# A change to a kernel

A Trainium2 kernel in raw Bass. Each change is traced through the code before it is run; then its result is given, and at the end why.

## The inputs

From the reference program:

~~~python
kernel_name = 'mk_pixart_seq_d4_seqx_r8_1edab1'
~~~

The reference program's inputs, by name, type and shape:

~~~text
x: float32 [16, 128, 128]
cond_1024: float32 [16, 128]
ctx_1024: float32 [16, 77, 128]
mask_BxS2_bf1: bool [16, 77]
mask_SxS_bk0: bool [128, 128]
L0_xcond_adaLN_W: float32 [128, 1152]
L0_xcond_adaLN_b: float32 [1152]
L0_xcond_norm1_w: float32 [128]
L0_xcond_qkv_W: float32 [128, 384]
L0_xcond_attn_out_W: float32 [128, 128]
L0_xcond_normc_w: float32 [128]
L0_xcond_cq_W: float32 [128, 128]
L0_xcond_ck_W: float32 [128, 128]
L0_xcond_cv_W: float32 [128, 128]
L0_xcond_co_W: float32 [128, 128]
L0_xcond_norm2_w: float32 [128]
L0_xcond_mlp_W1: float32 [128, 512]
L0_xcond_mlp_b1: float32 [512]
L0_xcond_mlp_W2: float32 [512, 128]
L0_xcond_mlp_b2: float32 [128]
L1_xcond_Wq: float32 [128, 128]
L1_xcond_bq: float32 [128]
L1_xcond_Wkv: float32 [128, 256]
L1_xcond_bkv: float32 [256]
L1_xcond_Wp: float32 [128, 128]
L1_xcond_bp: float32 [128]
L1_xcond_Wss_q: float32 [128, 256]
L1_xcond_bss_q: float32 [256]
L1_xcond_Wss_kv: float32 [128, 256]
L1_xcond_bss_kv: float32 [256]
L2_xcond_ada_w: float32 [128, 768]
L2_xcond_ada_b: float32 [768]
L2_xcond_qkv_w: float32 [128, 384]
L2_xcond_qkv_b: float32 [384]
L2_xcond_self_o_w: float32 [128, 128]
L2_xcond_self_o_b: float32 [128]
L2_xcond_norm2_g: float32 [128]
L2_xcond_norm2_b: float32 [128]
L2_xcond_q_w: float32 [128, 128]
L2_xcond_q_b: float32 [128]
L2_xcond_kv_w: float32 [128, 256]
L2_xcond_kv_b: float32 [256]
L2_xcond_cross_o_w: float32 [128, 128]
L2_xcond_cross_o_b: float32 [128]
L2_xcond_mlp_w1: float32 [128, 512]
L2_xcond_mlp_b1: float32 [512]
L2_xcond_mlp_w2: float32 [512, 128]
L2_xcond_mlp_b2: float32 [128]
L3_xcond_ln_gamma: float32 [128]
L3_xcond_ln_beta: float32 [128]
L3_xcond_Wq: float32 [128, 128]
L3_xcond_Wk: float32 [128, 128]
L3_xcond_Wv: float32 [128, 128]
L3_xcond_router_W: float32 [384, 3]
L3_xcond_router_b: float32 [3]
L3_xcond_e_w1: float32 [3, 384, 256]
L3_xcond_e_b1: float32 [3, 256]
L3_xcond_e_w2: float32 [3, 256, 128]
L3_xcond_e_b2: float32 [3, 128]
L3_xcond_gate_w1: float32 [384, 128]
L3_xcond_gate_b1: float32 [128]
L3_xcond_gate_w2: float32 [128, 128]
L3_xcond_gate_b2: float32 [128]
L3_xcond_out_w: float32 [128, 128]
L3_xcond_out_b: float32 [128]
~~~

## The kernel

This version passes the check below. Parts that the changes do not touch are left out, as marked.

~~~python
from contextlib import ExitStack
import numpy as np
import concourse.bass as bass
from concourse import mybir
F32 = mybir.dt.float32
BF16 = mybir.dt.bfloat16
U8 = mybir.dt.uint8
ACT = mybir.ActivationFunctionType
ALU = mybir.AluOpType
AX = mybir.AxisListType.X
B, T, D, C = 16, 128, 128, 77
H, HD = 16, 8
GB = 4
NS = B // GB
N = GB * T
NC = GB * C
HALF = T // 2
BIG = 2.0 ** 100
SCALE = float(HD) ** -0.5
S_PARTS = [("ada0", 9), ("ssq", 2), ("sskv", 2), ("ada2", 6), ("e1a", 6), ("g1a", 1)]
W_PARTS = [("qkv0", 3), ("wp1", 1), ("so2", 1), ("co2", 1), ("ck0", 1), ("cv0", 1), ("ao0", 1), ("cq0", 1),
           ("co0", 1), ("wkv1", 2), ("m10", 4), ("m20", 4), ("wq1", 1), ("qkv2", 3), ("q2", 1), ("kv2", 2),
           ("m12", 4), ("m22", 4), ("q3", 1), ("k3", 1), ("v3", 1), ("e1", 12), ("e2", 6), ("g1", 2), ("g2", 1),
           ("ow3", 1)]
NW_FIRST = 8
def block_table(parts):
    at, n = {}, 0
    for name, k in parts:
        at[name] = n
        n += k
    return at, n
S_AT, NSW = block_table(S_PARTS)
W_AT, NW = block_table(W_PARTS)
C_PARTS = [("modb", 21), ("n1", 1), ("nc", 1), ("n2", 1), ("g2", 1), ("b2", 1), ("gam", 1), ("bet", 1),
           ("bq1", 1), ("bk1", 1), ("bv1", 1), ("qb2", 1), ("kb2", 1), ("vb2", 1), ("cq2", 1), ("ck2", 1),
           ("cv2", 1), ("m10", 4), ("m12", 4), ("hmask", 16)]
C_AT, NCOL = block_table(C_PARTS)
T_ANCHOR, T_COND, NT = 18, 25, 26
MODS = ([(S_AT["ada0"] + c, 0) for c in (0, 1, 3, 4, 6, 7)] + [(S_AT["ssq"] + c, 1) for c in (0, 1)]
        + [(S_AT["sskv"] + c, 1) for c in (0, 1)] + [(S_AT["ada2"] + c, 1) for c in (0, 1, 3, 4)]
        + [(S_AT["e1a"] + c, 0) for c in range(6)] + [(S_AT["g1a"], 0)])
NORMS = [(0, 1, "n1"), (2, 3, "nc"), (4, 5, "n2"), (7, 6, None), (9, 8, None), (10, 11, None), None,
         (12, 13, None), None]
GATES = [(S_AT["ada0"] + 2, 0), (S_AT["ada0"] + 5, 0), (S_AT["ada0"] + 8, 0), (S_AT["ada2"] + 2, 1),
         (S_AT["ada2"] + 5, 1)]
NG = len(GATES)
R_M0, R_P1, R_S2, R_C2, R_M2, R_OUT, R_GATE, R_E = 0, 1, 2, 3, 4, 5, 6, 7
NR = 10
FOLDED = [(R_P1, "bv1", "wp1"), (R_S2, "vb2", "so2"), (R_C2, "cv2", "co2")]
NLN, NAT = 9, 5
ATT = [dict(kw=T, q="qkv0", k=1, v=2, bq=None, bk=None, o="ao0", row=None, gate=0),
# ... lines 52 to 55 left out
KBLK = [W_AT["qkv0"] + 1, W_AT["ck0"], W_AT["wkv1"], W_AT["qkv2"] + 1, W_AT["kv2"]]
VBLK = [W_AT["qkv0"] + 2, W_AT["cv0"], W_AT["wkv1"] + 1, W_AT["qkv2"] + 2, W_AT["kv2"] + 1]
X3_PARTS = ["q", "k", "v", "s", "pt", "ev", "lg", "lt"] + [f"h{c}" for c in range(7)] + ["e0", "e1", "e2", "rt", "g", "y"]
ORDER = [(0, 0), (0, 1), (1, 0), (0, 2), (1, 1), (2, 0), (0, 3), (1, 2), (2, 1), (3, 0),
         (1, 3), (2, 2), (3, 1), (4, 0), (2, 3), (3, 2), (4, 1), (3, 3), (4, 2), (4, 3)]
POS = {block: p for p, block in enumerate(ORDER)}
JOBS = len(ORDER) * GB
END = 16 * len(ORDER)
def along(*units):
    return [(share, u) for share, *us in units for u in us]
CHAINS = [
# ... lines 67 to 85 left out
TAILS = [(16 * 14, 16 * 18), (16 * 17, END + 16), (16 * 19, END + 60), (END + 16, END + 76)]
def chain_slots(k, s):
    if k == NAT:
        return TAILS[s]
    end = 16 * POS[k, s] - 6
    if k:
        return 16 * (POS[k - 1, s] + 1), end
    return max(16 * POS[k, s] - 28, 0), end
def values_slot(k, s):
    p = POS[k, s]
    before = [q for (_, s2), q in POS.items() if s2 % 2 == s % 2 and q < p]
    return 16 * (max(before) + 1) if before else 0
# ... lines 98 to 100 left out
        for k, chain in enumerate(CHAINS):
# ... lines 102 to 111 left out
PLACED = placed()
UNITS = [("B", u, 0) for _, u in CHAINS[0]] + [("START", None, None)]
# ... lines 114 to 123 left out
def lin_bank(st, s, job):
    return LIN_AT[(st, s, job)] % 2
def lin_turn(st, s, job):
    return LIN_AT[(st, s, job)] // 2 + 1
def order_of(s, *wanted):
    return [u[0] for kind, u, s2 in UNITS if kind == "B" and s2 == s and u in wanted]
def groups_of(unit):
    return [s for kind, u, s in UNITS if kind == "B" and u == unit]
GATED = ["o0", "o1", "m0", "o3", "m1", "x3"]
LN_ORDER = [[int(st[1:]) for st in order_of(s, *((f"l{k}", "stat") for k in range(NLN)))] for s in range(NS)]
GATED_ORDER = [order_of(s, *((st, "y") for st in GATED)) for s in range(NS)]
GATE_USES = [(u[0], s) for kind, u, s in UNITS if kind == "B" and u[1] == "y" and u[0] in GATED and u[0] != "x3"]
QB_ORDER = [(int(u[0][1:]), s) for kind, u, s in UNITS if kind == "B" and u[0][0] == "p" and u[1] == "q"]
NGB = 4
assert all(groups_of(("x3", part)) == groups_of(("x3", "s")) for part in X3_PARTS)
assert all(groups_of(("p0", part)) == list(range(NS)) for part in "kq")
def norm_turn(k, s):
    return LN_ORDER[s].index(k) + 1
def gated_turn(st, s):
    return GATED_ORDER[s].index(st) + 1
def job_turn(j, part=0, per=1):
    return j * per + part + 1
def job_of(j):
    return ORDER[j // GB] + (j % GB,)
def last_job(k, s):
    return POS[k, s] * GB + GB - 1
def x3_turn(s):
    return groups_of(("x3", "s")).index(s) + 1
def build(nc, x_in, ctx_in, ctxT_in, condT_in, ws_in, w_in, col_in, vcol_in, row_in, rw_in, rb_in, gb_in, mqk_in, mkq_in,
          mc_in, cos_in, sin_in, ident_in, ind_in, onesp_in, out):
    ctx = ExitStack()
    with ctx:
        def sb(name, shape, dt=F32):
            return ctx.enter_context(nc.sbuf_tensor(name, shape, dt))
        def ps(name, shape, dt=F32):
            return ctx.enter_context(nc.psum_tensor(name, shape, dt))
        def sem(name):
            return ctx.enter_context(nc.semaphore(name))
        lin = ps("lin", [128, 2, 512])
        big = ps("big", [128, 4, 512])
        avp = ps("avp", [128, 512])
        mtp = ps("mtp", [128, 1024], BF16)
        W = sb("W", [128, NW, 128])
# ... lines 167 to 176 left out
        ident = sb("ident", [128, 128])
# ... lines 178 to 184 left out
        onesp = sb("onesp", [128, 4, 32])
# ... lines 186 to 194 left out
        xs, ctxs, ctxT, mv, bst, rstd, xn, hT, qT, qb, kT, oT = [], [], [], [], [], [], [], [], [], [], [], []
        for s in range(NS):
# ... lines 197 to 206 left out
            kT.append(sb(f"kT{s}", [128, N]))
            oT.append(sb(f"oT{s}", [128, N]))
        ctx_t = [t[0:C].rearrange("p (b d) -> p b d", b=GB) for t in ctxs]
        ctxh = [t[:, 0:NC] for t in ctxs]
        Vp2 = [sb(f"Vp{i}", [128, GB, H, 32]) for i in range(2)]
        hid2 = [sb(f"hid{i}", [128, 7, N]) for i in range(2)]
        Vp, hid = ([pair[s % 2] for s in range(NS)] for pair in (Vp2, hid2))
        gring = sb("gring", [128, NGB, GB, 128])
        WS = hid[1][:].rearrange("p c n -> p (c n)")[:, 0:NSW * 128].rearrange("p (k d) -> p k d", d=128)
        row, row_left, row_left2 = (hid[0][0:NR, 4, i * D:(i + 1) * D] for i in range(3))
        row_part = sb("row_part", [NR, 3, D], BF16)
        vcol = hid[0][:, 5, 0:3 * NR].rearrange("p (c r) -> p c r", r=NR)
        mx3 = [sb(f"mx3{s}", [128, 4, GB]) for s in range(NS)]
        pr3 = [sb(f"pr3{s}", [128, 3, GB, 3]) for s in range(NS)]
        lgT = [qT[s][0:3, :] for s in range(NS)]
        qm = sb("qm", [128, 2, 4, T])
        kbm = sb("kbm", [128, 2, 4, 128], BF16)
        P = sb("P", [128, H, T])
        gbrow, grow = (P[0:B, i * NG:(i + 1) * NG, :].rearrange("p g d -> p (g d)") for i in range(2))
        mhl = sb("mhl", [128, 128], BF16)
        mT = sb("mT", [128, T], BF16)
        rden = sb("rden", [128, T])
        gdram = nc.dram_tensor("gate_rows", (B, NG * 128), F32, kind="Internal").ap()
        cond_in, consts_in, w_first_in, w_rest_in = (sem(n) for n in ("cond_in", "consts_in", "w_first_in", "w_rest_in"))
        gate_rows_out = sem("gate_rows_out")
        x_in_s = [sem(f"x_loaded{s}") for s in range(NS)]
        ctx_in_s = [sem(f"ctx_loaded{s}") for s in range(NS)]
        g_in = [sem(f"gates_loaded{i}") for i in range(NGB)]
        stored = [sem(f"stored{s}") for s in range(NS)]
        zeroed = sem("zeroed")
        silu_done = sem("silu_done")
        mods_done, modv_done, tab_done = sem("mods_done"), sem("modv_done"), sem("tab_done")
        mask_in = sem("mask_in")
        gates_mm, grow_done = sem("gates_mm"), sem("grow_done")
        setup_dve = sem("setup_dve")
        rows_done, rows_in = sem("rows_done"), sem("rows_in")
        bias_mm = sem("bias_mm")
        lin_full = [sem(f"lin_full{i}") for i in range(2)]
        lin_free = [sem(f"lin_free{i}") for i in range(2)]
        ln_bn, ln_stats, ln_eps, ln_rstd, ln_xn = ([sem(f"{n}{s}") for s in range(NS)] for n in (
            "ln_bn", "ln_stats", "ln_eps", "ln_rstd", "ln_xn"))
        rope_parts, rope_q, rope_k, qb_ready = (sem(n) for n in ("rope_parts", "rope_q", "rope_k", "qb_ready"))
        heads_ready = sem("heads_ready")
        qm_ready, kbm_ready = sem("qm_ready"), sem("kbm_ready")
        s_full, m_ready, mt_full, mt_ready = (sem(n) for n in (
            "s_full", "m_ready", "mt_full", "mt_ready"))
        st_full, st_free, av_full, rden_ready, av_free = (sem(n) for n in (
            "st_full", "st_free", "av_full", "rden_ready", "av_free"))
        x_ready = [sem(f"x_ready{s}") for s in range(NS)]
        x3_max, x3_neg, x3_sum, x3_rec, x3_p = (sem(n) for n in ("x3_max", "x3_neg", "x3_sum", "x3_rec", "x3_p"))
        r3_max, r3_exp, r3_sum, r3_rec, r3_p = (sem(n) for n in ("r3_max", "r3_exp", "r3_sum", "r3_rec", "r3_p"))
        NCOND, NCONST, NREST = 4, 13, 3
        gate_of = {"o0": 0, "o1": 1, "m0": 2, "o3": 3, "m1": 4}
        def wblk(name, k=0, n=1):
            a = W_AT[name] + k
            return W[:, a, :] if n == 1 else W[:, a:a + n, :]
        def c_(name, k=0):
            a = C_AT[name] + k
            return col[:, a:a + 1]
        def hold(eng):
            eng.nop(nofuse=True)
        def lin_ready(eng, st, s, job):
            eng.wait_ge(lin_full[lin_bank(st, s, job)], lin_turn(st, s, job))
        def lin_taken(eng, st, s, job):
            eng.wait_ge(lin_free[lin_bank(st, s, job)], lin_turn(st, s, job) + 1)
            hold(eng)
        def lin_ap(st, s, job, p=128):
            return lin[0:p, lin_bank(st, s, job), :]
        def diag(s, kw):
            v = Vp[s][0:kw]
            return bass.AP(tensor=v.tensor, offset=v.offset, ap=[list(v.ap[0]), [128, 16], [40, 4], [1, 8]])
        def res_ready(eng, st, s):
            before = {"l0": None, "l1": "o0", "l2": "o1", "l3": "m0", "l5": "o2", "l6": "o3", "l7": "o4", "l8": "m1"}[st]
            if before in GATED:
                eng.wait_ge(x_ready[s], gated_turn(before, s))
            elif before:
                lin_taken(eng, before, s, "y")
        block = ctx.enter_context(nc.Block())
        @block.sync
        def _(sp):
# ... lines 287 to 299 left out
            def gates(n):
                st, s = GATE_USES[n]
                g = gate_of[st]
                src = gdram[s * GB:(s + 1) * GB, g * 128:(g + 1) * 128]
                sp.dma_start(gring[:, n % NGB], src.partition_broadcast(128)).then_inc(g_in[n % NGB], 16)
# ... lines 305 to 307 left out
            used = 0
            for kind, u, s in UNITS:
                if kind == "B" and u[1] == "y" and u[0] in GATED:
                    sp.wait_ge(x_ready[s], gated_turn(u[0], s))
                    if u[0] == "x3":
                        sp.dma_start(out[:, s * GB:(s + 1) * GB, :], xs[s][:]).then_inc(stored[s], 16)
                    else:
                        used += 1
                        if used + NGB <= len(GATE_USES):
                            gates(used + NGB - 1)
            for s in range(NS):
                sp.wait_ge(stored[s], 16)
        @block.gpsimd
        def _(pool):
            nc.gpsimd.memset(mhalf[:], -0.5).then_inc(zeroed, 1)
            for i in range(2):
                nc.gpsimd.memset(Vp2[i][:], 0.0).then_inc(zeroed, 1)
            pool.wait_ge(heads_ready, 1)
            pool.wait_ge(zeroed, 3)
            def norm(k, s):
                t = C if k == 4 else 128
                eps = 1e-6 if k in (5, 6, 7) else 1e-5
                pool.wait_ge(ln_stats[s], norm_turn(k, s))
                hold(pool)
                nc.gpsimd.tensor_scalar(rstd[s][0:t, 0, :], mv[s][0:t, :, 1], eps, None, ALU.add).then_inc(ln_eps[s], 1)
                pool.wait_ge(ln_eps[s], norm_turn(k, s))
                nc.gpsimd.tensor_tensor(rstd[s][0:t, 1, :], rstd[s][0:t, 0, :], mhalf[0:t, :],
                                        ALU.pow).then_inc(ln_rstd[s], 1)
            mask = hm4[:].unsqueeze(2)
            def keys(j):
                a, s, b = job_of(j)
                kw = ATT[a]["kw"]
                if a == 0:
                    pool.wait_ge(rope_k, s + 1)
                else:
                    lin_taken(pool, f"p{a}", s, "k")
                if j >= 2:
                    pool.wait_ge(s_full, job_turn(j - 2, 1, 2))
                k = kT[s][:, b * kw:(b + 1) * kw].unsqueeze(1)
                nc.gpsimd.tensor_tensor(kbm[:, j % 2, :, 0:kw], k.broadcast_to([128, 4, kw]),
                                        mask.broadcast_to([128, 4, kw]), ALU.mult).then_inc(kbm_ready, 1)
            def queries(j):
                a, s, b = job_of(j)
                if a == 0:
                    pool.wait_ge(rope_q, s + 1)
                else:
                    lin_taken(pool, f"p{a}", s, "q")
                if j >= 2:
                    pool.wait_ge(st_full, job_turn(j - 2, 1, 2))
                q = qT[s][:, b * T:(b + 1) * T].unsqueeze(1)
                nc.gpsimd.tensor_tensor(qm[:, j % 2], q.broadcast_to([128, 4, T]),
                                        mask.broadcast_to([128, 4, T]), ALU.mult).then_inc(qm_ready, 1)
            for kind, u, s in UNITS:
                if kind == "START":
# ... lines 362 to 371 left out
        def _(act):
            act.wait_ge(cond_in, 16 * NCOND)
            nc.scalar.activation(scondT[:], condT[:], ACT.Silu).then_inc(silu_done, 1)
            act.dma_start(W[:, 0:NW_FIRST, :], w_in[:, 0:NW_FIRST, :]).then_inc(w_first_in, 16)
            for i in range(NREST):
                a, b = (NW_FIRST + (NW - NW_FIRST) * k // NREST for k in (i, i + 1))
                act.dma_start(W[:, a:b, :], w_in[:, a:b, :]).then_inc(w_rest_in, 16)
            act.wait_ge(grow_done, 1)
            act.dma_start(gdram, grow).then_inc(gate_rows_out, 16)
            act.wait_ge(rows_done, 1)
            for i in range(3):
                act.dma_start(rowb[i:i + 1], row_part[:, i, :]).then_inc(rows_in, 16)
            act.wait_ge(consts_in, 16 * NCONST)
            act.wait_ge(tab_done, 1)
            def copy_out(st, s, job, dst, src, bias=None):
                lin_ready(act, st, s, job)
                kw = {} if bias is None else {"bias": bias}
                nc.scalar.activation(dst, src, ACT.Identity, **kw).then_inc(lin_free[lin_bank(st, s, job)], 1)
            def norm(k, s):
                st, t = f"l{k}", (C if k == 4 else 128)
                lin_ready(act, st, s, "t")
                src = lin_ap(st, s, "t")
                dst = ctxh[s] if k == 4 else hT[s][:]
                for b in range(GB):
                    i = nc.scalar.activation(dst[:, b * t:(b + 1) * t], src[:, b * t:(b + 1) * t], ACT.Identity,
                                             bias=tab[:, 2 * k + 1, s * GB + b:s * GB + b + 1],
                                             scale=tab[:, 2 * k, s * GB + b:s * GB + b + 1])
                i.then_inc(lin_free[lin_bank(st, s, "t")], 1)
            def project(a, s, part):
                A, st = ATT[a], f"p{a}"
                if a > 0 and part != "v":
                    dst, n, bias = (qT, N, A["bq"]) if part == "q" else (kT, GB * A["kw"], A["bk"])
                    copy_out(st, s, part, dst[s][:, 0:n], lin_ap(st, s, part)[:, 0:n], c_(bias) if bias else None)
            def exps(j, half):
                a, s, b = job_of(j)
                act.wait_ge(st_full, job_turn(j, half, 2))
                hidden = {} if ATT[a]["kw"] == T else {
                    "bias": maskcol[:, s * GB + b:s * GB + b + 1] if a == 1 else padcol[:]}
                nc.scalar.activation(P[:, 8 * half:8 * half + 8, :],
                                     big[:, 2 * half:2 * half + 2, :].rearrange("p g (h q) -> p (g h) q", h=4),
                                     ACT.Exp, scale=SCALE, **hidden).then_inc(st_free, 1)
            def mlp(k, s, c):
                st = f"m{k}"
                lin_ready(act, st, s, f"h{c}")
                nc.scalar.activation(hid[s][:, c, :], lin_ap(st, s, f"h{c}"), ACT.Gelu_apprx_tanh,
                                     bias=c_("m10" if k == 0 else "m12", c)).then_inc(
                                         lin_free[lin_bank(st, s, f"h{c}")], 1)
            def mixture(s, part):
                st = "x3"
                if part == "k":
                    copy_out(st, s, "k", kT[s][:, 0:NC], lin_ap(st, s, "k")[:, 0:NC])
                elif part == "s":
                    act.wait_ge(x3_neg, x3_turn(s))
                    lin_ready(act, st, s, "s")
                    for b in range(GB):
                        i = nc.scalar.activation(xn[s][:, b, 0:C], lin_ap(st, s, "s")[:, b * C:(b + 1) * C], ACT.Exp,
# ... lines 428 to 433 left out
                elif part == "lt":
                    lin_taken(act, st, s, "lt")
                    nc.scalar.activation(pr3[s][:, 1], pr3[s][:, 0], ACT.Exp).then_inc(r3_exp, 1)
                elif part[0] == "h":
                    c = int(part[1:])
                    lin_ready(act, st, s, part)
                    for b in range(GB):
                        i = nc.scalar.activation(hid[s][:, c, b * T:(b + 1) * T],
# ... lines 442 to 444 left out
                elif part == "rt":
                    copy_out(st, s, "rt", oT[s][:], lin_ap(st, s, "rt"))
                elif part == "g":
                    lin_ready(act, st, s, "g")
                    nc.scalar.activation(hid[s][:, 5, :], lin_ap(st, s, "g"), ACT.Sigmoid).then_inc(
                        lin_free[lin_bank(st, s, "g")], 1)
            for kind, u, s in UNITS:
                if kind == "START":
                    act.wait_ge(gate_rows_out, 16)
                elif kind == "A" and s == 0:
                    exps(u, 0)
                    exps(u, 1)
                elif kind == "B":
                    st, part = u
                    k = int(st[1:])
                    if part == "t":
                        norm(k, s)
                    elif st[0] == "p":
                        project(k, s, part)
                    elif st[0] == "m" and part != "y":
                        mlp(k, s, int(part[1:]))
                    elif st == "x3":
                        mixture(s, part)
        @block.vector
        def _(dve):
            v = nc.vector
            n_setup = [0]
            def chain(i):
                n_setup[0] += 1
                i.then_inc(setup_dve, 1)
                dve.wait_ge(setup_dve, n_setup[0])
            v.memset(rowb[:], 0.0).then_inc(lin_free[0], 1)
            chain(v.memset(mcb[:], 0.0))
            v.memset(rden[:], 0.0).then_inc(lin_free[1], 1)
            v.memset(oneb[:], 1.0)
            chain(v.memset(mhl[:], 0.0))
            v.memset(mT[:], 0.0).then_inc(av_free, 1)
            v.memset(mhl[0:1, 0:1], 0.0).then_inc(st_free, 2)
            dve.wait_ge(consts_in, 16 * NCONST)
            dve.wait_ge(cond_in, 16 * NCOND)
            v.tensor_copy(identb[:], ident[:])
            v.tensor_reduce(hm4[:], col[:, C_AT["hmask"]:C_AT["hmask"] + H].rearrange("p (g h) -> p h g", h=4), AX,
                            ALU.add).then_inc(heads_ready, 1)
            chain(v.tensor_reduce(sel4[:], ident[:].rearrange("p (g c) -> p c g", c=32)[:, 0:4, :], AX, ALU.add))
            v.tensor_scalar(indb[:], sel4[:].unsqueeze(2).broadcast_to([128, 4, 128]), -1.0, None, ALU.mult)
            for dst, src in ((mqk, mqk8), (mkq, mkq8), (mcb[0:1, 0:B * C], mc8)):
                v.tensor_scalar(dst[:], src[:], -1.0, BIG, ALU.add, ALU.mult)
            chain(v.tensor_reduce(padcol[:], ident[:, C:128], AX, ALU.add))
            v.tensor_scalar(padcol[:], padcol[:], -4.0 * BIG, None, ALU.mult).then_inc(mask_in, 1)
            dve.wait_ge(mods_done, 1)
            v.tensor_scalar(maskcol[:], big[:, 3, 0:B], SCALE, padcol[:], ALU.mult, ALU.add)
            chain(v.tensor_tensor(modv[:], big[:, 0, 0:21 * B].rearrange("p (c b) -> p c b", b=B),
                                  col[:, 0:21].unsqueeze(2).broadcast_to([128, 21, B]), ALU.add))
            for k, site in enumerate(NORMS):
                if site is None:
                    for r, nm in enumerate(("g2", "b2") if k == 6 else ("gam", "bet")):
                        v.tensor_copy(tab[:, 2 * k + r, :], c_(nm).broadcast_to([128, B]))
                    continue
                shift, scale, wcol = site
                w = c_(wcol) if wcol else 1.0
                v.tensor_scalar(tab[:, 2 * k, :], modv[:, scale, :], 1.0, w, ALU.add, ALU.mult)
                v.tensor_copy(tab[:, 2 * k + 1, :], modv[:, shift, :])
            v.tensor_copy(tab[:, T_ANCHOR:T_ANCHOR + 7, :], modv[:, 14:21, :])
            chain(v.tensor_copy(tab[:, T_COND, :], condT[:]))
            dve.wait_ge(w_first_in, 16)
            for i in range(2):
                wv = wblk("qkv0", i).rearrange("p (h t j) -> p h t j", t=2, j=4)
                rv = Wrot[:, i, :].rearrange("p (h t j) -> p h t j", t=2, j=4)
                v.tensor_scalar(rv[:, :, 0, :], wv[:, :, 1, :], -1.0, None, ALU.mult)
                i_ = v.tensor_copy(rv[:, :, 1, :], wv[:, :, 0, :])
            i_.then_inc(tab_done, 1)
# ... lines 516 to 544 left out
            def apply(k, s):
                t = C if k == 4 else 128
                src = ctx_t[s] if k == 4 else xs[s]
                dve.wait_ge(ln_stats[s], norm_turn(k, s))
                dve.wait_ge(ln_rstd[s], norm_turn(k, s))
                for b in range(GB):
                    i = v.tensor_scalar((ctx_t if k == 4 else xn)[s][0:t, b, :], src[0:t, b, :], mv[s][0:t, b, 0:1],
                                        rstd[s][0:t, 1, b:b + 1], ALU.subtract, ALU.mult)
                i.then_inc(ln_xn[s], 1)
            def values(a, s):
                st, kw = f"p{a}", ATT[a]["kw"]
                earlier = [p for (_, s2), p in POS.items() if s2 % 2 == s % 2 and p < POS[a, s]]
                if earlier:
                    dve.wait_ge(av_full, job_turn(max(earlier) * GB + GB - 1))
                lin_ready(dve, st, s, "v")
                v.tensor_copy(diag(s, kw), lin_ap(st, s, "v", kw).rearrange(
                    "p (c h d) -> p c h d", h=4, d=8)).then_inc(lin_free[lin_bank(st, s, "v")], 1)
            def project(a, s, part):
# ... lines 563 to 566 left out
                if a == 0:
# ... lines 568 to 570 left out
                    for job, tbl, to in ((part + "a", cosT, dst), (part + "b", sinT, oT)):
                        lin_ready(dve, st, s, job)
                        v.tensor_tensor(to[s][:].rearrange("p (b t) -> p b t", b=GB),
                                        lin_ap(st, s, job).rearrange("p (b t) -> p b t", b=GB),
                                        tbl[:].unsqueeze(1).broadcast_to([128, GB, T]), ALU.mult).then_inc(
                                            lin_free[lin_bank(st, s, job)], 1)
                    lin_taken(dve, st, s, part + "a")
                    lin_taken(dve, st, s, part + "b")
                    v.tensor_tensor(dst[s][:], dst[s][:], oT[s][:], ALU.add).then_inc(done, 1)
                if part == "q":
                    if a == 0:
                        dve.wait_ge(rope_q, s + 1)
                    else:
                        lin_taken(dve, st, s, "q")
                    v.tensor_copy(qb[s][:], qT[s][:]).then_inc(qb_ready, 1)
            def maxima(j, half):
                kw = ATT[job_of(j)[0]]["kw"]
                dve.wait_ge(s_full, job_turn(j, half, 2))
                v.tensor_reduce(mhl[:].rearrange("p (g c) -> p g c", c=32)[:, 2 * half:2 * half + 2, 0:4],
                                big[:, 2 * half:2 * half + 2, 0:4 * kw].rearrange("p g (h k) -> p g h k", h=4), AX,
                                ALU.max).then_inc(m_ready, 1)
            def turned(j):
                dve.wait_ge(mt_full, job_turn(j))
                v.tensor_copy(mT[:], mtp[:, 0:T]).then_inc(mt_ready, 1)
            def normalise(j):
                _, s, b = job_of(j)
                n = job_turn(j)
                dve.wait_ge(av_full, n)
                v.reciprocal(rden[:], avp[:, T:2 * T]).then_inc(rden_ready, 1)
                dve.wait_ge(rden_ready, n)
                v.tensor_tensor(oT[s][:, b * T:(b + 1) * T], avp[:, 0:T], rden[:], ALU.mult).then_inc(av_free, 1)
            def add_result(st, s, gate):
                lin_ready(dve, st, s, "y")
                y = lin_ap(st, s, "y").rearrange("p (b d) -> p b d", b=GB)
                free = lin_free[lin_bank(st, s, "y")]
                if gate is None:
                    v.tensor_tensor(xs[s][:], xs[s][:], y, ALU.add).then_inc(free, 1)
                else:
                    gy = oT[s][:].rearrange("p (b d) -> p b d", b=GB)
                    v.tensor_tensor(gy, y, gate, ALU.mult).then_inc(free, 1)
                    lin_taken(dve, st, s, "y")
                    v.tensor_tensor(xs[s][:], xs[s][:], gy, ALU.add).then_inc(x_ready[s], 1)
            def mixture(s, part):
                st = "x3"
# ... lines 615 to 621 left out
                elif part == "s":
                    lin_ready(dve, st, s, "s")
                    v.tensor_reduce(mx3[s][:, 0, :], lin_ap(st, s, "s")[:, 0:NC].rearrange("p (b c) -> p b c", b=GB), AX,
                                    ALU.max).then_inc(x3_max, 1)
                    dve.wait_ge(x3_max, one)
                    v.tensor_scalar(mx3[s][:, 1, :], mx3[s][:, 0, :], -float(D) ** -0.5, None,
                                    ALU.mult).then_inc(x3_neg, 1)
                elif part == "pt":
                    lin_taken(dve, st, s, "s")
                    v.tensor_reduce(mx3[s][:, 2, :], xn[s][:, :, 0:C], AX, ALU.add).then_inc(x3_sum, 1)
                    dve.wait_ge(x3_sum, one)
                    v.reciprocal(mx3[s][:, 3, :], mx3[s][:, 2, :]).then_inc(x3_rec, 1)
                    dve.wait_ge(x3_rec, one)
                    v.tensor_tensor(xn[s][:, :, 0:C], xn[s][:, :, 0:C],
                                    mx3[s][:, 3, :].unsqueeze(2).broadcast_to([128, GB, C]), ALU.mult).then_inc(x3_p, 1)
                    lin_ready(dve, st, s, "pt")
                    v.tensor_copy(oT[s][0:C, :], lin_ap(st, s, "pt", C)).then_inc(lin_free[lin_bank(st, s, "pt")], 1)
                elif part == "lt":
                    lin_ready(dve, st, s, "lt")
                    lt = lin_ap(st, s, "lt")[:, 0:3 * GB].rearrange("p (b e) -> p b e", e=3)
                    v.tensor_reduce(mx3[s][:, 0, :], lt, AX, ALU.max).then_inc(r3_max, 1)
                    dve.wait_ge(r3_max, one)
                    v.tensor_tensor(pr3[s][:, 0], lt, mx3[s][:, 0, :].unsqueeze(2).broadcast_to([128, GB, 3]),
                                    ALU.subtract).then_inc(lin_free[lin_bank(st, s, "lt")], 1)
                elif part == "h2":
                    dve.wait_ge(r3_exp, one)
                    v.tensor_reduce(mx3[s][:, 1, :], pr3[s][:, 1], AX, ALU.add).then_inc(r3_sum, 1)
                    dve.wait_ge(r3_sum, one)
                    v.reciprocal(mx3[s][:, 2, :], mx3[s][:, 1, :]).then_inc(r3_rec, 1)
                    dve.wait_ge(r3_rec, one)
                    v.tensor_tensor(pr3[s][:, 2], pr3[s][:, 1], mx3[s][:, 2, :].unsqueeze(2).broadcast_to([128, GB, 3]),
                                    ALU.mult).then_inc(r3_p, 1)
                elif part[0] == "e" and part != "ev":
                    e = int(part[1:])
# ... lines 656 to 704 left out
        def _(pe):
            mm = nc.tensor.matmul
            pe.wait_ge(cond_in, 16 * NCOND)
            pe.wait_ge(silu_done, 1)
            for c, (blk, silu) in enumerate(MODS):
                i = mm(big[:, 0, c * B:(c + 1) * B], WS[:, blk, :], (scondT if silu else condT)[:], start=True, stop=True)
            pe.wait_ge(mask_in, 1)
            for b in range(B):
                i = mm(big[:, 3, b:b + 1], mcb[:, b * C:b * C + 128], oneb[:, 0:1], start=True, stop=True)
            i.then_inc(mods_done, 1)
            for c, (blk, silu) in enumerate(GATES):
                dst = big[0:B, 1, c * 128:(c + 1) * 128] if c < 4 else avp[0:B, 0:128]
                i = mm(dst, (scondT if silu else condT)[:], WS[:, blk, :], start=True, stop=True)
            i.then_inc(gates_mm, 1)
            pe.wait_ge(consts_in, 16 * NCONST)
            pe.wait_ge(w_first_in, 16)
            for c, (_, _, wn) in enumerate(FOLDED):
                i = mm(big[0:NR, 2, 0:128], vcol[:, c, :], wblk(wn), start=(c == 0), stop=(c == len(FOLDED) - 1))
            i.then_inc(bias_mm, 1)
            pe.wait_ge(tab_done, 1)
            def take(st, s, job):
                pe.wait_ge(lin_free[lin_bank(st, s, job)], lin_turn(st, s, job))
            def give(st, s, job, i):
                i.then_inc(lin_full[lin_bank(st, s, job)], 1)
            def linear(st, s, job, parts, n, m=128):
                take(st, s, job)
                for c, (w, a) in enumerate(parts):
                    i = mm(lin_ap(st, s, job, m)[:, 0:n], w, a, start=(c == 0), stop=(c == len(parts) - 1))
                give(st, s, job, i)
            def tokens(st, s, job, src, wts, bias=None, t=T):
                take(st, s, job)
                o = lin_ap(st, s, job, t)
                if bias is not None:
                    mm(o.rearrange("p (b d) -> p b d", b=GB), oneb[:, 0:t],
                       rowb[:, bias, :].unsqueeze(1).broadcast_to([128, GB, 128]), start=True, stop=False,
                       skip_group_check=True)
                for b in range(GB):
                    for c, (a, w) in enumerate(zip(src, wts)):
                        i = mm(o[:, b * 128:(b + 1) * 128], a[:, b * t:(b + 1) * t], w,
                               start=(c == 0 and bias is None), stop=(c == len(wts) - 1), skip_group_check=True)
                give(st, s, job, i)
            def norm(k, s):
                st, t = f"l{k}", (C if k == 4 else 128)
                take(st, s, "t")
                pe.wait_ge(ln_xn[s], norm_turn(k, s))
                for b in range(GB):
                    i = nc.tensor.transpose(lin_ap(st, s, "t")[:, b * t:(b + 1) * t],
                                            (ctx_t if k == 4 else xn)[s][0:t, b, :], ident[0:t, 0:t])
                give(st, s, "t", i)
# ... lines 754 to 774 left out
            def scores(j, half):
                a, s, b = job_of(j)
                kw = ATT[a]["kw"]
                if half == 0:
                    if b == 0:
                        pe.wait_ge(qb_ready, QB_ORDER.index((a, s)) + 1)
                    pe.wait_ge(kbm_ready, job_turn(j))
                pe.wait_ge(st_free, job_turn(j, half, 2))
                for g in (2 * half, 2 * half + 1):
                    o = big[:, g, 0:4 * kw].rearrange("p (h k) -> p h k", h=4)
                    if a == 0:
                        mm(o, identb[:], mqk[:].unsqueeze(1).broadcast_to([128, 4, T]), start=True, stop=False)
                    elif a == 1:
                        mm(o, oneb[:, 0:T], mcb[:, (s * GB + b) * C:(s * GB + b + 1) * C].unsqueeze(1).broadcast_to([128, 4, C]),
                           start=True, stop=False)
                for g in (2 * half, 2 * half + 1):
                    r = slice(32 * g, 32 * g + 32)
                    o = big[:, g, 0:4 * kw].rearrange("p (h k) -> p h k", h=4)
                    i = mm(o, qb[s][r, b * T:(b + 1) * T], kbm[r, j % 2, :, 0:kw], start=(a > 1), stop=True)
                i.then_inc(s_full, 1)
            def turn(j):
                pe.wait_ge(m_ready, job_turn(j, 1, 2))
                nc.tensor.transpose(mtp[:, 0:T], mhl[:], identb[:]).then_inc(mt_full, 1)
            def scores_t(j):
                a, s, b = job_of(j)
                kw = ATT[a]["kw"]
                pe.wait_ge(m_ready, job_turn(j, 1, 2))
                if a == 0:
                    for g in range(4):
                        mm(big[:, g, :].rearrange("p (h q) -> p h q", h=4), identb[:],
                           mkq[:].unsqueeze(1).broadcast_to([128, 4, T]), start=True, stop=False, skip_group_check=True)
                pe.wait_ge(qm_ready, job_turn(j))
                for g in range(4):
                    r = slice(32 * g, 32 * g + 32)
                    mm(big[:, g, :].rearrange("p (h q) -> p h q", h=4), kT[s][r, b * kw:b * kw + 128],
                       qm[r, j % 2], start=(a > 0), stop=False, skip_group_check=True)
                pe.wait_ge(mt_ready, job_turn(j))
                for hh in range(4):
                    for g in range(4):
                        r = slice(32 * g, 32 * g + 32)
                        i = mm(big[:, g, hh * T:(hh + 1) * T], indb[r, hh, :], mT[r], start=False, stop=(hh == 3),
                               skip_group_check=True)
                        if hh == 3 and g % 2 == 1:
                            i.then_inc(st_full, 1)
            def av(j, part):
                a, s, b = job_of(j)
                if part == 0:
                    lin_taken(pe, f"p{a}", s, "v")
                    pe.wait_ge(st_free, job_turn(j, 1, 2) + 2)
                    pe.wait_ge(av_free, job_turn(j))
                for hh in range(4):
                    for g in range(4):
                        w = Vp[s][:, b, 4 * g + hh, :] if part == 0 else onesp[:, hh, :]
                        i = mm(avp[32 * g:32 * g + 32, part * T:(part + 1) * T], w, P[:, 4 * g + hh, :],
                               start=(hh == 0), stop=(hh == 3), skip_group_check=True)
                if part == 1:
                    i.then_inc(av_full, 1)
            def outproj(a, s):
                pe.wait_ge(av_free, job_turn(last_job(a, s)) + 1)
                tokens(f"o{a}", s, "y", [oT[s][:]], [wblk(ATT[a]["o"])], ATT[a]["row"])
            def mlp(k, s, part):
                st = f"m{k}"
                w1, w2 = ("m10", "m20") if k == 0 else ("m12", "m22")
                if part != "y":
                    if part == "h0":
                        lin_taken(pe, "l2" if k == 0 else "l7", s, "t")
                    linear(st, s, part, [(wblk(w1, int(part[1:])), hT[s][:])], N)
                    return
                for c in range(4):
                    lin_taken(pe, st, s, f"h{c}")
                tokens(st, s, "y", [hid[s][:, c, :] for c in range(4)], [wblk(w2, c) for c in range(4)],
                       R_M0 if k == 0 else R_M2)
            def mixture(s, part):
                st = "x3"
                h, ev, ct = hT[s][:], kT[s][:], ctxT[s][:].rearrange("p b c -> p (b c)")
                if part == "q":
                    lin_taken(pe, "l8", s, "t")
                    linear(st, s, "q", [(wblk("q3"), h)], N)
                elif part == "k":
# ... lines 854 to 856 left out
                elif part == "s":
                    for job in ("q", "k"):
                        lin_taken(pe, st, s, job)
                    take(st, s, "s")
                    for b in range(GB):
# ... lines 862 to 895 left out
                elif part[0] == "e":
                    e = int(part[1:])
                    for r in range(2):
                        lin_taken(pe, st, s, f"h{2 * e + r}")
                    tokens(st, s, part, [hid[s][:, 2 * e + r, :] for r in range(2)],
                           [wblk("e2", 2 * e + r) for r in range(2)], R_E + e)
                elif part == "rt":
                    lin_taken(pe, st, s, "e2")
                    take(st, s, "rt")
                    for b in range(GB):
                        i = nc.tensor.transpose(lin_ap(st, s, "rt")[:, b * T:(b + 1) * T], xn[s][:, b, :], ident[:])
                    give(st, s, "rt", i)
                elif part == "g":
                    lin_taken(pe, st, s, "h6")
                    tokens(st, s, "g", [hid[s][:, 6, :]], [wblk("g2")], R_GATE)
                elif part == "y":
                    lin_taken(pe, st, s, "rt")
                    tokens(st, s, "y", [oT[s][:]], [wblk("ow3")], R_OUT)
            for kind, u, s in UNITS:
                if kind == "START":
                    pe.wait_ge(rows_done, 1)
                    pe.wait_ge(rows_in, 48)
                    for half in range(2):
                        scores(0, half)
                elif kind == "A":
                    if s == 0:
                        turn(u)
                        scores_t(u)
                    elif s == 3:
                        av(u, 0)
                        av(u, 1)
                    elif u + 1 < JOBS:
                        scores(u + 1, s - 1)
                elif kind == "B":
                    st, part = u
                    k = int(st[1:])
                    if u == ("p1", "k"):
                        pe.wait_ge(ctx_in_s[s], 32)
                        if s == 0:
                            pe.wait_ge(w_rest_in, 16 * NREST)
                    if part == "t":
                        norm(k, s)
                    elif st[0] == "p":
# ... lines 939 to 945 left out
def shape_constants():
# ... lines 947 to 949 left out
    cos = np.tile(np.cos(emb).astype(np.float32).T, (H, 2))
    sin = np.tile(np.sin(emb).astype(np.float32).T, (H, 2))
# ... lines 952 to 954 left out
    onesp = np.zeros((128, 4, 32), np.float32)
    for hh in range(4):
# ... lines 957 to 959 left out
def kernel(**inputs):
# ... lines 961 to 963 left out
    cos, sin, ident, ind, onesp, hmask = shape_constants()
    def blocks(w):
        r, c = w.shape[0] // 128, w.shape[1] // 128
        return w.reshape(r, 128, c, 128).transpose(1, 0, 2, 3).reshape(128, r * c, 128)
    e1, e2 = a["L3_xcond_e_w1"], a["L3_xcond_e_w2"]
    parts = {"ada0": a["L0_xcond_adaLN_W"], "qkv0": a["L0_xcond_qkv_W"], "ao0": a["L0_xcond_attn_out_W"],
             "cq0": a["L0_xcond_cq_W"], "ck0": a["L0_xcond_ck_W"], "cv0": a["L0_xcond_cv_W"],
             "co0": a["L0_xcond_co_W"], "m10": a["L0_xcond_mlp_W1"], "m20": a["L0_xcond_mlp_W2"],
             "wq1": a["L1_xcond_Wq"], "wkv1": a["L1_xcond_Wkv"], "wp1": a["L1_xcond_Wp"],
             "ssq": a["L1_xcond_Wss_q"], "sskv": a["L1_xcond_Wss_kv"], "ada2": a["L2_xcond_ada_w"],
             "qkv2": a["L2_xcond_qkv_w"], "so2": a["L2_xcond_self_o_w"], "q2": a["L2_xcond_q_w"],
# ... lines 975 to 977 left out
    parts = {name: blocks(v) for name, v in parts.items()}
    parts.update(e1=np.concatenate([blocks(e1[e][:256]) for e in range(3)], axis=1),
                 e1a=np.concatenate([blocks(e1[e][256:]) for e in range(3)], axis=1),
                 g1=blocks(a["L3_xcond_gate_w1"][:256]), g1a=blocks(a["L3_xcond_gate_w1"][256:]),
                 e2=np.concatenate([blocks(e2[e]) for e in range(3)], axis=1))
    assert all(parts[name].shape[1] == n for name, n in S_PARTS + W_PARTS)
    ws, w = (np.ascontiguousarray(np.concatenate([parts[name] for name, _ in p], axis=1)) for p in (S_PARTS, W_PARTS))
    def cols(v):
        return v.reshape(-1, 128).T
# ... lines 987 to 1001 left out
    for c, (r, name, _) in enumerate(FOLDED):
# ... lines 1003 to 1017 left out
    for name, arr in arrays:
        ins[f"in_{name}"] = arr
        dt = U8 if arr.dtype == bool else mybir.dt.from_np(arr.dtype)
        args.append(nc.dram_tensor(f"in_{name}", arr.shape, dt, kind="ExternalInput").ap())
    out = nc.dram_tensor("out", (T, B, D), F32, kind="ExternalOutput").ap()
# ... lines 1023 to 1026 left out
~~~

## The check

Each version is built for the chip and then run in the instruction-level simulator with its race detector on. The run must end, and the outputs must be finite and agree with the reference within bounds. A version can fail by a data race, a semaphore race, a deadlock, NaN or inf, wrong values, a read of memory that it has not written, or a refusal by the build. The simulator fills memory that was never written with NaN and refuses most reads of bytes that still belong to an earlier tile.

## Change 1, to the kernel above

~~~diff
--- before.py
+++ after.py
@@ -225,7 +225,11 @@
         gbrow, grow = (P[0:B, i * NG:(i + 1) * NG, :].rearrange("p g d -> p (g d)") for i in range(2))
         mhl = sb("mhl", [128, 128], BF16)
         mT = sb("mT", [128, T], BF16)
+        den = sb("den", [128, T])
         rden = sb("rden", [128, T])
+        rsw = sb("rsw", [128, T])
+        upper = sb("upper", [128, 4])
+        up16 = sb("up16", [128, T])
         gdram = nc.dram_tensor("gate_rows", (B, NG * 128), F32, kind="Internal").ap()
         cond_in, consts_in, w_first_in, w_rest_in = (sem(n) for n in ("cond_in", "consts_in", "w_first_in", "w_rest_in"))
         gate_rows_out = sem("gate_rows_out")
@@ -233,7 +237,7 @@
         ctx_in_s = [sem(f"ctx_loaded{s}") for s in range(NS)]
         g_in = [sem(f"gates_loaded{i}") for i in range(NGB)]
         stored = [sem(f"stored{s}") for s in range(NS)]
-        zeroed = sem("zeroed")
+        zeroed, ones_in = sem("zeroed"), sem("ones_in")
         silu_done = sem("silu_done")
         mods_done, modv_done, tab_done = sem("mods_done"), sem("modv_done"), sem("tab_done")
         mask_in = sem("mask_in")
@@ -250,8 +254,9 @@
         qm_ready, kbm_ready = sem("qm_ready"), sem("kbm_ready")
         s_full, m_ready, mt_full, mt_ready = (sem(n) for n in (
             "s_full", "m_ready", "mt_full", "mt_ready"))
-        st_full, st_free, av_full, rden_ready, av_free = (sem(n) for n in (
-            "st_full", "st_free", "av_full", "rden_ready", "av_free"))
+        st_full, st_free, av_full, av_free, parts_ready, den_mixed, rden_ready, rsw_ready, o_ready = (sem(n) for n in (
+            "st_full", "st_free", "av_full", "av_free", "parts_ready", "den_mixed", "rden_ready", "rsw_ready",
+            "o_ready"))
         x_ready = [sem(f"x_ready{s}") for s in range(NS)]
         x3_max, x3_neg, x3_sum, x3_rec, x3_p = (sem(n) for n in ("x3_max", "x3_neg", "x3_sum", "x3_rec", "x3_p"))
         r3_max, r3_exp, r3_sum, r3_rec, r3_p = (sem(n) for n in ("r3_max", "r3_exp", "r3_sum", "r3_rec", "r3_p"))
@@ -324,6 +329,11 @@
                 nc.gpsimd.memset(Vp2[i][:], 0.0).then_inc(zeroed, 1)
             pool.wait_ge(heads_ready, 1)
             pool.wait_ge(zeroed, 3)
+            for i in range(2):
+                heads = Vp2[i][:].rearrange("p b (g hh) c -> p (b g) hh c", hh=4)
+                for hh in range(4):
+                    c = (8 * hh + 16) % 32
+                    nc.gpsimd.memset(heads[:, :, hh, c:c + 8], 1.0).then_inc(ones_in, 1)
             def norm(k, s):
                 t = C if k == 4 else 128
                 eps = 1e-6 if k in (5, 6, 7) else 1e-5
@@ -410,6 +420,13 @@
                 nc.scalar.activation(P[:, 8 * half:8 * half + 8, :],
                                      big[:, 2 * half:2 * half + 2, :].rearrange("p g (h q) -> p (g h) q", h=4),
                                      ACT.Exp, scale=SCALE, **hidden).then_inc(st_free, 1)
+            def parts(j):
+                _, s, b = job_of(j)
+                act.wait_ge(av_full, job_turn(j))
+                if j > 0:
+                    act.wait_ge(rden_ready, job_turn(j - 1))
+                nc.scalar.activation(den[:], avp[:, T:2 * T], ACT.Identity).then_inc(parts_ready, 1)
+                nc.scalar.activation(oT[s][:, b * T:(b + 1) * T], avp[:, 0:T], ACT.Identity).then_inc(parts_ready, 1)
             def mlp(k, s, c):
                 st = f"m{k}"
                 lin_ready(act, st, s, f"h{c}")
@@ -454,6 +471,8 @@
                 elif kind == "A" and s == 0:
                     exps(u, 0)
                     exps(u, 1)
+                elif kind == "A" and s == 3:
+                    parts(u)
                 elif kind == "B":
                     st, part = u
                     k = int(st[1:])
@@ -489,6 +508,9 @@
             v.tensor_scalar(indb[:], sel4[:].unsqueeze(2).broadcast_to([128, 4, 128]), -1.0, None, ALU.mult)
             for dst, src in ((mqk, mqk8), (mkq, mkq8), (mcb[0:1, 0:B * C], mc8)):
                 v.tensor_scalar(dst[:], src[:], -1.0, BIG, ALU.add, ALU.mult)
+            chain(v.tensor_reduce(upper[:], ident[:].rearrange("p (g c) -> p g c", c=32)[:, :, 16:32], AX, ALU.add))
+            chain(v.tensor_reduce(upper[:, 0:1], upper[:], AX, ALU.add))
+            v.tensor_copy(up16[:], upper[:, 0:1].broadcast_to([128, T]))
             chain(v.tensor_reduce(padcol[:], ident[:, C:128], AX, ALU.add))
             v.tensor_scalar(padcol[:], padcol[:], -4.0 * BIG, None, ALU.mult).then_inc(mask_in, 1)
             dve.wait_ge(mods_done, 1)
@@ -595,10 +617,18 @@
             def normalise(j):
                 _, s, b = job_of(j)
                 n = job_turn(j)
-                dve.wait_ge(av_full, n)
-                v.reciprocal(rden[:], avp[:, T:2 * T]).then_inc(rden_ready, 1)
+                o = oT[s][:, b * T:(b + 1) * T]
+                dve.wait_ge(parts_ready, 2 * n - 1)
+                v.copy_predicated(den[:], up16[:].bitcast(mybir.dt.uint32), avp[:, 0:T]).then_inc(den_mixed, 1)
+                dve.wait_ge(parts_ready, 2 * n)
+                v.copy_predicated(o, up16[:].bitcast(mybir.dt.uint32), avp[:, T:2 * T]).then_inc(av_free, 1)
+                dve.wait_ge(den_mixed, n)
+                v.reciprocal(rden[:], den[:]).then_inc(rden_ready, 1)
                 dve.wait_ge(rden_ready, n)
-                v.tensor_tensor(oT[s][:, b * T:(b + 1) * T], avp[:, 0:T], rden[:], ALU.mult).then_inc(av_free, 1)
+                v.stream_shuffle(rsw[:], rden[:], [(i + 16) % 32 for i in range(32)]).then_inc(rsw_ready, 1)
+                dve.wait_ge(rsw_ready, n)
+                dve.wait_ge(av_free, n + 1)
+                v.tensor_tensor(o, o, rsw[:], ALU.mult).then_inc(o_ready, 1)
             def add_result(st, s, gate):
                 lin_ready(dve, st, s, "y")
                 y = lin_ap(st, s, "y").rearrange("p (b d) -> p b d", b=GB)
@@ -722,6 +752,7 @@
                 i = mm(big[0:NR, 2, 0:128], vcol[:, c, :], wblk(wn), start=(c == 0), stop=(c == len(FOLDED) - 1))
             i.then_inc(bias_mm, 1)
             pe.wait_ge(tab_done, 1)
+            pe.wait_ge(ones_in, 8)
             def take(st, s, job):
                 pe.wait_ge(lin_free[lin_bank(st, s, job)], lin_turn(st, s, job))
             def give(st, s, job, i):
@@ -816,21 +847,19 @@
                                skip_group_check=True)
                         if hh == 3 and g % 2 == 1:
                             i.then_inc(st_full, 1)
-            def av(j, part):
+            def av(j):
                 a, s, b = job_of(j)
-                if part == 0:
-                    lin_taken(pe, f"p{a}", s, "v")
-                    pe.wait_ge(st_free, job_turn(j, 1, 2) + 2)
-                    pe.wait_ge(av_free, job_turn(j))
-                for hh in range(4):
-                    for g in range(4):
-                        w = Vp[s][:, b, 4 * g + hh, :] if part == 0 else onesp[:, hh, :]
-                        i = mm(avp[32 * g:32 * g + 32, part * T:(part + 1) * T], w, P[:, 4 * g + hh, :],
-                               start=(hh == 0), stop=(hh == 3), skip_group_check=True)
-                if part == 1:
-                    i.then_inc(av_full, 1)
+                lin_taken(pe, f"p{a}", s, "v")
+                pe.wait_ge(st_free, job_turn(j, 1, 2) + 2)
+                pe.wait_ge(av_free, job_turn(j))
+                for nb in range(2):
+                    for hh in (2 * nb, 2 * nb + 1):
+                        for g in range(4):
+                            i = mm(avp[32 * g:32 * g + 32, nb * T:(nb + 1) * T], Vp[s][:, b, 4 * g + hh, :],
+                                   P[:, 4 * g + hh, :], start=(hh == 2 * nb), stop=(hh == 2 * nb + 1), skip_group_check=True)
+                i.then_inc(av_full, 1)
             def outproj(a, s):
-                pe.wait_ge(av_free, job_turn(last_job(a, s)) + 1)
+                pe.wait_ge(o_ready, job_turn(last_job(a, s)))
                 tokens(f"o{a}", s, "y", [oT[s][:]], [wblk(ATT[a]["o"])], ATT[a]["row"])
             def mlp(k, s, part):
                 st = f"m{k}"
@@ -922,8 +951,7 @@
                         turn(u)
                         scores_t(u)
                     elif s == 3:
-                        av(u, 0)
-                        av(u, 1)
+                        av(u)
                     elif u + 1 < JOBS:
                         scores(u + 1, s - 1)
                 elif kind == "B":
~~~

### Trace

1. The hunks, in order.
- Buffers: `den`, `rsw`, `up16` [128, T] and `upper` [128, 4] are added in SBUF.
- Semaphores: `ones_in`, `parts_ready`, `den_mixed`, `rsw_ready`, `o_ready` are added.
- Pool: eight memsets of 1.0 into column strips of `Vp2`, each incrementing `ones_in`.
- ACT: `parts(j)` copies `avp[:, T:2*T]` to `den` and `avp[:, 0:T]` to `oT`; called at `kind == "A" and s == 3`.
- DVE setup: `upper` is reduced twice, then broadcast into `up16`.
- DVE `normalise`: two `copy_predicated`, a reciprocal, a `stream_shuffle`, a multiply.
- PE: waits `ones_in` 8; `av(j)` issues 16 matmuls rather than 32; `outproj` waits `o_ready`.

2. Layout of `Vp`. `diag` has steps 128, 40, 1, so head hh of group g holds its values in columns 8hh..8hh+7 of its 32. The ones start at `c = (8 * hh + 16) % 32`: 16, 24, 0, 8 for hh = 0..3. Each strip is disjoint from the values of the same head. The view `p (b g) hh c` has a merged step of 128 (b steps 512, four g of 128), so `heads[:, :, hh, c:c + 8]` is [128, 16, 8] inside the tile.

3. Arithmetic of `av`. For nb = 0, heads 0 and 1 accumulate into columns 0:T: rows 0-15 of each quadrant are values and rows 16-31 are denominators. For nb = 1, heads 2 and 3 go to T:2T: rows 0-15 are denominators, rows 16-31 values. `den` begins as the second half and takes the first where `up16` is nonzero, so rows 0-7, 8-15, 16-23, 24-31 are the denominators of heads 2, 3, 0, 1. The shuffle by 16 brings heads 0, 1, 2, 3 to the rows of their values. `oT` takes the first half below row 16 and the second above. The values agree with the old result, and no row of `den` lacks a denominator.

4. PSUM bits. Does `start=(hh == 2 * nb)` at nb = 1 destroy nb = 0? The group at 0:T is finished by then; the Trainium skill (PSUM) says `first_mm` clears bits over bank × quadrant but leaves data. Order within a quadrant is hh 0, 1, 2, 3, so no group is open across the second start. Closed.

5. Order of the ones. Zeroing comes first through `pool.wait_ge(zeroed, 3)`. The PE waits `ones_in` 8, and there are 2 × 4 increments. DVE `values` waits `lin_ready`, which is signalled by matmuls after that wait, so Pool and DVE writes are ordered too. Pool waits only `heads_ready`, incremented early by DVE, so there is no cycle. For keys 77..127 the ones multiply P entries driven to zero by `padcol` or `maskcol`.

6. Mask. `upper[p, g]` counts the diagonal in columns 16:32 of group g; summed, it is 1 where p % 32 >= 16. Both reductions are chained. `up16` is followed by the chained `padcol` reduction on the in-order DVE and is then read far later. The bits of 1.0 as uint32 are nonzero, of 0.0 zero. Each `copy_predicated` has one PSUM input and its mask in SBUF; all operands start at partition 0. Legal by the limit of one PSUM tensor input.

7. Semaphore values in `normalise`. Job 0: n = 1, waits `parts_ready` 1 and 2, `den_mixed` 1, `rden_ready` 1, `rsw_ready` 1, `av_free` 2 (the setup memset plus one). Job 40: n = 41, waits 81 and 82, then `av_free` 42. Job 79: 159, 160 and 81. ACT alone increments `parts_ready`, twice per job, in queue order. `outproj` waits `o_ready` for the last job of the group. All agree.

8. Reuse of `den`. `parts(j)` waits `rden_ready` j for j > 0, so the previous reciprocal has read it. `rsw` of job j is rewritten only after `dve.wait_ge(rden_ready, n)`; that reciprocal comes after the earlier multiply in the DVE queue, so its increment covers the multiply. Closed.

9. `oT` now has an ACT writer in `parts`. Is it ordered after DVE's earlier uses of `oT`? For a = 0 the rope sum increments `rope_q` and `rope_k`; Pool's `queries` and `keys` wait on these, the PE waits `qm_ready` and `kbm_ready`, and `av_full` follows. For a > 0 the gated product is consumed by the add that increments `x_ready`; the queries come from a later layer norm, whose predecessors `res_ready` lists. The statistics lines are left out, but the printed query path still passes through `av_full`. Closed on what is printed.

10. Deadlock. ACT at slot (u, 3) waits `av_full` u+1, which the PE raises in the same slot, and `rden_ready` u from job u-1. The PE's `av(u)` waits `av_free` u+1, which also needs `normalise(u-1)` on DVE. The slot calling `normalise` is left out; the new ACT wait asks nothing of a later DVE job than the PE's wait already did. No cycle appears.

11. Readers of `avp`. It is [128, 512] fp32: 2048 bytes per partition, exactly one bank. ACT issues:
`nc.scalar.activation(den[:], avp[:, T:2 * T], ...).then_inc(parts_ready, 1)`
`nc.scalar.activation(oT[s][...], avp[:, 0:T], ...).then_inc(parts_ready, 1)`
DVE issues:
`dve.wait_ge(parts_ready, 2 * n - 1)`
`v.copy_predicated(den[:], ..., avp[:, 0:T])`
For job 0 the DVE starts when `parts_ready` is 1, that is, when only the first activation is complete. The second activation is next in the ACT queue with no wait before it, and it reads `avp[:, 0:T]` on all 128 partitions. The DVE reads that same range of the same bank.

12. Does any line order these two reads? The second DVE wait, `2 * n`, comes after the first `copy_predicated`. ACT's second copy waits on nothing from DVE's `normalise` of the same job; `den_mixed` is waited on by DVE only. So no line does. Both are reads, so no value is overwritten, but the Trainium skill (PSUM) says two engines on one bank × quadrant at once raise `PSUM_COLLISION`, a ScalarE read beside a VectorE read included, and the hardware does not arbitrate. In the old `normalise`, DVE alone read `avp`. The overlap occurs on every job where DVE is not otherwise late.

13. The second `copy_predicated` waits for both activations, so it does not overlap ACT. The PE's next `av` waits `av_free`, raised by that last DVE read, and in-order DVE execution covers the first. Only the pair of step 11 is unordered.

14. Weighing. Layout, counts, initialisation and the hand-over of `oT` hold. The remaining fault is the unordered ACT and DVE read of the single `avp` bank, opened by the wait at `2 * n - 1`. It is a conflict by the chip's rule; the doubt is whether the detector reports a pair of reads. The forecast is a race of the bank-conflict kind, first at job 0; if read pairs are not reported, the version should pass.

Verdict before the run: it fails with a data race (chance of passing: 45 in 100).

### Result

The version failed with a data race.

~~~text
PsumBankConflict: PSUM bank conflict (core 0): DVE READ(avp) and the earlier Activation READ(avp) both use PSUM bank 6, partitions 0-31, and nothing orders them: the earlier instruction is Activation instruction #17 and engine DVE is only synchronized with Activation instructions through #16.
Prior Instruction I-961 : ACT Activation out=[dt.float32@oT0_set:[[512, 128], [1, 128]]] in=[dt.float32@avp_set:[[512, 128], [1, 128]], 0, 1, 0] func=ActivationFunctionType.Identity  update:S[parts_ready]++1
Current Instruction I-2258 : DVE CopyPredicated wait:S[parts_ready]>=1 out=[dt.float32@den_set:[[128, 128], [1, 128]]] in=[dt.uint32@up16_set:[[128, 128], [1, 128]], dt.float32@avp_set:[[512, 128], [1, 128]]]  update:S[den_mixed]++1
~~~

## Trying a fix

Steps 11 and 12 found this. I-961 is the ACT copy into `oT0`, Activation #17; I-2258 is the first `copy_predicated`, whose `parts_ready`>=1 covers only #16. Both read `avp` in bank 6. The first DVE read must wait for both copies, `2 * n`.

~~~diff
--- before.py
+++ after.py
@@ -619,7 +619,6 @@
                 n = job_turn(j)
                 o = oT[s][:, b * T:(b + 1) * T]
-                dve.wait_ge(parts_ready, 2 * n - 1)
+                dve.wait_ge(parts_ready, 2 * n)
                 v.copy_predicated(den[:], up16[:].bitcast(mybir.dt.uint32), avp[:, 0:T]).then_inc(den_mixed, 1)
-                dve.wait_ge(parts_ready, 2 * n)
                 v.copy_predicated(o, up16[:].bitcast(mybir.dt.uint32), avp[:, T:2 * T]).then_inc(av_free, 1)
                 dve.wait_ge(den_mixed, n)
~~~

At `2 * n` both ACT reads of job n - 1 are complete before either DVE read. The next ACT reads follow `av_full`, hence `av_free` from the last DVE read. The second ACT copy waits for nothing from DVE's `normalise` of the same job, so the stricter count adds no cycle. What remains is a fault that the early stop hid, most likely in the hand-over of `oT` or in left-out slot code; the printed orderings make that unlikely. Chance of passing: 87 in 100.

The patched version passed the check.

The run confirms that waiting for `2 * n` before the first `copy_predicated` removes the reported conflict, and that no hidden fault stopped this check; the patched version was not run on a chip. The patch cures the fault. It gives up only the overlap of that copy with ACT's second read, which the chip's rule forbids in this bank. The dropped later wait asked for the same count, so no order is lost. The try says that the first DVE read must wait for both copies, but that is one of two possible orders: ACT's second copy could instead wait for `den_mixed` of the same job, which orders it after the first `copy_predicated`. That form was not run.

## Why change 1 failed

The deciding rule is in the Trainium skill on PSUM: two engines may not access one bank × quadrant at the same time, two reads included. Before the change `normalise` on DVE made both reads of `avp` in each job, and `av_full` and `av_free` kept them apart from the PE's writes.

A chip would be harmed when the two reads overlap: the skill page reports `PSUM_COLLISION` on 20 of 20 executes for ScalarE read with VectorE read, with mostly wrong data. This kernel on a chip: not run.

The trace in hindsight. Steps 11 and 12 decided it, and they hold. Recounted for the failing version: DVE waits for `parts_ready` 1 and 2 in job 0, 81 and 82 in job 40, 159 and 160 in job 79, and for `av_free` 2, 42 and 81 in the same jobs; `ones_in` reaches 2 × 4 = 8. The patched version waits for `parts_ready` once per job, for 2, 82 and 160.

The first result settles the doubt in step 14: the detector does report a pair of reads. Step 9 rested in part on the left-out statistics lines and step 10 on the unseen caller of `normalise`; the patched version, which keeps the hand-over of `oT` and ACT's wait for `rden_ready`, raised no race or deadlock there in the simulator.

To carry over. When PSUM evacuation is split between ScalarE and VectorE, check that any two accesses by different engines to one bank × quadrant are ordered, one complete before the other starts, even if both only read. Either order will do, and the engines may take turns; a wait for the first of two copies covers only that copy.
